# A change to a kernel

A Trainium2 kernel in raw Bass. Each change is traced through the code before it is run; then its result is given, and at the end why.

## The inputs

From the reference program:

~~~python
kernel_name = 'mk_dlrm_tower_d1_rec_r8_15f584'
~~~

The reference program's inputs, by name, type and shape:

~~~text
dense_ctx: float32 [512, 16]
ids: int32 [512, 32]
tbl_0: float32 [1000, 256]
tbl_1: float32 [12500, 256]
tbl_2: float32 [1250, 256]
tbl_3: float32 [1250, 256]
tbl_4: float32 [1250, 256]
tbl_5: float32 [1000, 256]
tbl_6: float32 [12500, 256]
tbl_7: float32 [12500, 256]
tbl_8: float32 [1000, 256]
tbl_9: float32 [1000, 256]
tbl_10: float32 [1250, 256]
tbl_11: float32 [1250, 256]
tbl_12: float32 [12500, 256]
tbl_13: float32 [1000, 256]
tbl_14: float32 [1250, 256]
tbl_15: float32 [12500, 256]
tbl_16: float32 [12500, 256]
tbl_17: float32 [1000, 256]
tbl_18: float32 [1250, 256]
tbl_19: float32 [1000, 256]
tbl_20: float32 [12500, 256]
tbl_21: float32 [12500, 256]
tbl_22: float32 [1000, 256]
tbl_23: float32 [1250, 256]
tbl_24: float32 [1250, 256]
tbl_25: float32 [1000, 256]
tbl_26: float32 [1250, 256]
tbl_27: float32 [1000, 256]
tbl_28: float32 [1000, 256]
tbl_29: float32 [1000, 256]
tbl_30: float32 [1000, 256]
tbl_31: float32 [1250, 256]
W_top1: float32 [512, 512]
b_top1: float32 [512]
W_top2: float32 [512, 256]
b_top2: float32 [256]
W_top3: float32 [256, 1]
~~~

## The kernel

This version passes the check below. Lines that stand in the diff are not repeated here, as marked.

~~~python
from contextlib import ExitStack
import numpy as np
import concourse.bass as bass
from concourse import mybir
F32 = mybir.dt.float32
F32R = mybir.dt.float32r
I32 = mybir.dt.int32
ALU = mybir.AluOpType
ACT = mybir.ActivationFunctionType
P = 128
Q = 32
QUADS = P // Q
N_FIELDS = 32
LOOKED_UP = 4, 8
PER_GATHER = 4
SAMPLES = P // PER_GATHER
GROUP = QUADS
GROUPS = SAMPLES // GROUP
HALF_BATCHES = 8
HALF = HALF_BATCHES * SAMPLES
GATHERS = [(N_FIELDS - n) // PER_GATHER for n in LOOKED_UP]
FILLS = [(n + 1) // 2 for n in GATHERS]
BLOCK = 128
# ... lines 24 to 51 stand in the diff
    B = out.shape[1]
    NB = B // BLOCK
    NM = NB * BATCHES
# ... lines 55 to 68 stand in the diff
        def sem(name):
            return ctx.enter_context(nc.semaphore(name))
        ids_sb = sb("ids_sb", [P, CHUNKS + 2 * NG], I32)
        chunk_rows_sb = ids_sb[:, 0:CHUNKS].bitcast(F32)
# ... lines 73 to 85 stand in the diff
        w1_sb = sb("w1_sb", [P, JJ, H1])
        w2_sb = sb("w2_sb", [P, N1, H2])
        w3_sb = sb("w3_sb", [P, N2])
        b1_sb = sb("b1_sb", [P, N1])
        b2_sb = sb("b2_sb", [P, N2])
# ... lines 91 to 109 stand in the diff
        biases_in = sem("biases_in")
        ident_zeroed = sem("ident_zeroed")
        ident_set = sem("ident_set")
        ids_ready = sem("ids_ready")
        high_ready = sem("high_ready")
        low_ready = sem("low_ready")
        one_hot_ready = sem("one_hot_ready")
        chunk_used = sem("chunk_used")
        found_kept = sem("found_kept")
        gathered = [sem(f"gathered{n}") for n in range(ROWS)]
        transposed = sem("transposed")
        xt_act = sem("xt_act")
        xt_dve = sem("xt_dve")
        kept_act = sem("kept_act")
        kept_dve = sem("kept_dve")
        dots_done = sem("dots_done")
        moved_act = sem("moved_act")
        moved_dve = sem("moved_dve")
        l1_done = sem("l1_done")
        h1_ready = sem("h1_ready")
        l2_done = sem("l2_done")
        h2_ready = sem("h2_ready")
        l3_done = sem("l3_done")
        y_ready = sem("y_ready")
        stored = sem("stored")
        def half_of(n):
            return n // HALF_BATCHES
        def first_fill(n):
            return sum(FILLS[half_of(m)] for m in range(n))
        def batch_fill(f):
            n = next(m for m in range(NM) if f < first_fill(m + 1))
            return n, f - first_fill(n)
        def fill_gathers(f):
            n, u = batch_fill(f)
# ... lines 144 to 150 stand in the diff
        def fill_parts(f):
# ... lines 152 to 173 stand in the diff
            b, at = v // UNIT, s * Q + v % UNIT * UNIT * GROUPS
            first, number = batches[0], len(batches)
            bank, u = dots_place(v * UNIT + first)
            for q in range(QUADS):
                skip = int(q == 0)
# ... lines 179 to 184 stand in the diff
            sp.dma_start(ids_sb[:], ids).then_inc(ids_in, 16)
# ... lines 186 to 222 stand in the diff
                load_dense(b)
            sp.wait_ge(y_ready, NB)
            sp.dma_start(out, y[:]).then_inc(stored, 16)
            sp.wait_ge(stored, 16)
        @block.gpsimd
        def _(pool):
            nc.gpsimd.memset(ident[:], 0.0).then_inc(ident_zeroed, 1)
            pool.wait_ge(ident_zeroed, 1)
            nc.gpsimd.affine_select(out=ident[:], in_=ident[:], compare_op=ALU.not_equal, fill=1.0, base=0,
                                    pattern=[[-1, P]], channel_multiplier=1).then_inc(ident_set, 1)
            pool.wait_ge(ids_ready, 1)
            for f in range(NF):
                if fill_gathers(f)[-1] >= ROWS:
                    pool.wait_ge(transposed, next(e for e in range(f) if fill_gathers(f)[-1] - ROWS in fill_gathers(e)) + 1)
                for i in fill_gathers(f):
                    nc.gpsimd.indirect_dma_start(
                        rows[:, i % ROWS, :], None, table, bass.IndirectOffsetOnAxis(ap=row_ids[:, i:i + 1], axis=0)
                    ).then_inc(gathered[i % ROWS], 16)
        @block.vector
        def _(dve):
            nc.vector.memset(pairs[0:Q, :, 0, :], 0.0).then_inc(no_pairs_zeroed, 1)
            dve.wait_ge(ids_in, 16)
# ... lines 245 to 269 stand in the diff
            def move(v, quads, batches=range(UNIT)):
                dve.wait_ge(dots_done, v * UNIT + batches[-1] + 1)
                if v % UNIT == 0 and v // UNIT >= 2:
                    dve.wait_ge(l1_done, N1 * (v // UNIT - 1))
                for s in quads:
                    for to, source in moves(v, s, batches):
                        done = nc.vector.tensor_copy(to, source)
# ... lines 277 to 320 stand in the diff
                    act.wait_ge(transposed, f + 1)
# ... lines 322 to 328 stand in the diff
            def move(v, quads, batches=range(UNIT)):
                act.wait_ge(dots_done, v * UNIT + batches[-1] + 1)
                if v % UNIT == 0 and v // UNIT >= 2:
                    act.wait_ge(l1_done, N1 * (v // UNIT - 1))
                for s in quads:
                    for to, source in moves(v, s, batches):
                        done = nc.scalar.copy(to, source)
                done.then_inc(moved_act, 1)
            def relu1(b, of, chunks):
                act.wait_ge(l1_done, b * N1 + chunks[-1] + 1)
                if b:
                    act.wait_ge(l2_done, b * N2)
                for k in chunks:
                    nc.scalar.activation(h1[:, k, :], of[k], ACT.Relu, bias=b1_sb[:, k:k + 1]).then_inc(h1_ready, 1)
            def relu2(b, of, chunks):
                act.wait_ge(l2_done, b * N2 + chunks[-1] + 1)
                for k in chunks:
                    nc.scalar.activation(h2[:, k, :], of[k], ACT.Relu, bias=b2_sb[:, k:k + 1]).then_inc(h2_ready, 1)
            def keep_y(b, of):
                act.wait_ge(l3_done, b + 1)
                nc.scalar.copy(y[:, b * BLOCK:(b + 1) * BLOCK], of).then_inc(y_ready, 1)
# ... lines 350 to 410 stand in the diff
                for t, i in enumerate(fill_gathers(f)):
# ... lines 412 to 421 stand in the diff
                    pe.wait_ge(xt_act, on_act)
                    if on_dve:
                        pe.wait_ge(xt_dve, on_dve)
                    if n % 2:
                        pe.wait_ge(kept_dve, n // 2 + 1)
                    else:
                        pe.wait_ge(kept_act, n // 2 + 1)
                    if n % UNIT == 0 and v >= 2 or n == NM - 1:
                        unit = v - 2 if n < NM - 1 else v - 1
                        pe.wait_ge(moved_act, unit + 1)
                        pe.wait_ge(moved_dve, unit + 1)
                bank, u = dots_place(n)
                for g in groups:
                    for c in range(DC):
                        for s in range(GROUP):
                            x = xt[:, n % KEEP, c, g * GROUP + s, :]
                            done = nc.tensor.matmul(dots_ps[bank][Q * s:Q * (s + 1), u, g, :], x, x,
                                                    start=(c == 0), stop=(c == DC - 1))
                if groups[-1] == GROUPS - 1:
                    done.then_inc(dots_done, 1)
            def layer1(b, n, columns, to):
                for j in columns:
                    done = nc.tensor.matmul(to, w1_sb[:, j, n * P:(n + 1) * P], pairs[:, b % 2, j, :],
                                            start=(j == 0), stop=(j == JJ - 1))
                if columns[-1] == JJ - 1:
                    done.then_inc(l1_done, 1)
            def pairs_complete(b):
                moved = UNIT * (b + 1) + (b == NB - 1)
                pe.wait_ge(moved_dve, moved)
                pe.wait_ge(moved_act, moved)
                pe.wait_ge(dense_in, 16 * (b + 1))
            def layer1_half(b, i):
                if i == 0:
# ... lines 455 to 462 stand in the diff
            def layer2(n, k, to):
                done = nc.tensor.matmul(to[n], w2_sb[:, k, n * P:(n + 1) * P], h1[:, k, :],
                                        start=(k == 0), stop=(k == N1 - 1))
                if k == N1 - 1:
                    done.then_inc(l2_done, 1)
            def layer3(b, to):
                pe.wait_ge(h2_ready, N2 * (b + 1))
                for k in range(N2):
# ... lines 471 to 510 stand in the diff
                        layer2(n, k - 1, last_l2_ps)
            layer3(b, last_l3_ps)
def kernel(**inputs):
    import concourse.bacc as bacc
    from concourse.bass_utils import run_bass_kernel_spmd
    a = {k: np.asarray(v) for k, v in inputs.items()}
    ids, dense = a["ids"], a["dense_ctx"]
    B, F = ids.shape
    nb, nm = B // BLOCK, B // SAMPLES
    tables = [a[f"tbl_{f}"] for f in range(F)]
    by_size = sorted(range(F), key=lambda f: -tables[f].shape[0])
    most, least = max(LOOKED_UP), min(LOOKED_UP)
    order = sorted(by_size[:F - most]) + sorted(by_size[F - most:F - least]) + sorted(by_size[F - least:])
    looked_up = order[F - least:] + order[F - most:F - least]
    samples = np.arange(B).reshape(nb, GROUP, BATCHES, GROUPS).transpose(0, 2, 3, 1).reshape(nm, SAMPLES)
    ids_m = ids[samples]
    gathered = order[:F - least]
    first_row = np.cumsum([0] + [tables[f].shape[0] for f in gathered[:-1]]).astype(np.int32)
    places = [(m, t * PER_GATHER) for m in range(nm) for t in range(GATHERS[m // HALF_BATCHES])]
    per_gather = np.stack([ids_m[m][:, gathered[t:t + PER_GATHER]].reshape(P) for m, t in places], axis=1)
    base = np.stack([np.tile(first_row[t:t + PER_GATHER], SAMPLES) for m, t in places], axis=1)
    chunks = 8
    n_rows = tables[looked_up[0]].shape[0]
    kr = P
    assert n_rows <= kr * chunks and all(tables[f].shape[0] == n_rows for f in looked_up)
    filled = [np.pad(tables[f], ((0, kr * chunks - n_rows), (0, 0))) for f in looked_up]
    chunk_rows = np.arange(kr * chunks, dtype=np.float32).reshape(kr, chunks)
    W1 = a["W_top1"]
    H1 = W1.shape[1]
    row_of = np.zeros((F, F), np.int64)
    iu, ju = np.triu_indices(F, k=1)
    row_of[iu, ju] = row_of[ju, iu] = np.arange(len(iu))
    i, j = np.nonzero(np.triu(np.ones((F, F), np.int64), k=1))
    w1 = np.zeros((QUADS, Q, JJ, H1), W1.dtype)
    w1[j // JJ, i, j % JJ] = W1[row_of[np.array(order)[i], np.array(order)[j]]]
    w1[0, 0:dense.shape[1], 0] = W1[len(iu):]
    arrays = {
        "table": np.concatenate([tables[f] for f in gathered], axis=0),
        "ids": np.concatenate([chunk_rows.view(np.int32), per_gather, base], axis=1),
        "small_tables": np.stack([t.reshape(kr, chunks, -1) for t in filled]),
        "small_ids": ids_m[:, :, looked_up].reshape(B, most).T[None],
        "dense": dense.T,
        "w1": w1.reshape(P, JJ, H1),
        "b1": a["b_top1"].reshape(-1, P).T,
        "w2": a["W_top2"].reshape(H1 // P, P, -1).transpose(1, 0, 2),
        "b2": a["b_top2"].reshape(-1, P).T,
        "w3": a["W_top3"].reshape(-1, P).T,
    }
    arrays = {k: np.ascontiguousarray(v) for k, v in arrays.items()}
    nc = bacc.Bacc("TRN2", target_bir_lowering=False, num_devices=1)
    args = [nc.dram_tensor(k, v.shape, mybir.dt.from_np(v.dtype), kind="ExternalInput").ap() for k, v in arrays.items()]
    args.append(nc.dram_tensor("out", (1, B), F32, kind="ExternalOutput").ap())
    build_tower(nc, *args)
    got = run_bass_kernel_spmd(nc, [arrays], core_ids=[0]).results[0]["out"]
    return got.reshape(B, 1)
~~~

## The check

Each version is built for the chip and then run in the instruction-level simulator with its race detector on. The run must end, and the outputs must be finite and agree with the reference within bounds. A version can fail by a data race, a semaphore race, a deadlock, NaN or inf, wrong values, a read of memory that it has not written, or a refusal by the build. The simulator fills memory that was never written with NaN and refuses most reads of bytes that still belong to an earlier tile.

## Change 1, to the kernel above

~~~diff
--- before.py
+++ after.py
@@ -24,28 +24,25 @@
 BATCHES = BLOCK // SAMPLES
 UNIT = 2
 JJ = N_FIELDS // QUADS
-KEEP = 5
+KEEP = 7
 ROWS = 28
-TABLES = 4
-VISIT_IDS = 4
+TABLES = 2
+TABLE_IDS = 4
 ONE_HOTS = 8
 AHEAD = 4
-DVE_QUADS = 3
 LAST_QUADS = range(2), range(2, QUADS)
-FILL_BEHIND = [2, 4, 6, 7, 9, 11, 13, 15]
-EARLY = len(FILL_BEHIND)
-TWOS_AT = [1, 2] * 10 + [1, 1]
-DOTS_AT = [*range(0, 24, 2), *range(24, 32), 33, 34, 36, 37, 39, 40, 42, 43, 45, 46]
-MOVES_AT = {7: 0, 15: 1, 23: 2, 28: 3, 32: 4, 38: 5, 44: 6}
-FIRST_HALF_AT = 47
-LAYER1_AT = {24: (0, [0]), 25: (0, [1, 2]), 26: (0, [3]), 27: (0, [4]), 28: (0, [5]), 29: (0, [6, 7]),
-             30: (1, [0]), 31: (1, [1]), 32: (1, [2]), 33: (1, [3]), 34: (1, [4]), 35: (1, [5, 6]), 36: (1, [7]),
-             40: (2, [0]), 41: (2, [1, 2, 3]), 42: (2, [4]), 43: (2, [5]), 44: (2, [6, 7])}
-RELU1_AT = {30: 0, 37: 1, 45: 2}
-LAYER2_AT = {32: 0, 38: 1, 46: 2}
-RELU2_AT = {33: 0, 39: 1, 47: 2}
-LAYER3_AT = {34: 0, 40: 1}
-KEEP_AT = {35: 0, 41: 1}
+FILLS_BEHIND = {2: (0, 1), 4: (2, 3), 6: (4, 5), 8: (6, 7), 10: (8, 9), 12: (10, 11), 14: (12, 13)}
+EARLY = 14
+ROUND_FILLS = 3
+LEAD_DOTS = [[0], [2], [4], [6], [8], [10], [13], [15], [17], [19], [21], [23], [25], [27, 28]]
+TRAIL_DOTS = [[1], [3], [5], [7], [9], [11, 12], [14], [16], [18], [20], [22], [24], [26], [29]]
+ROUNDS = len(LEAD_DOTS)
+TWOS_IN = [3, 3, 3, 3, 2, 2] + [0] * (ROUNDS - 6)
+LAYER1_IN = {5: (0, [0]), 6: (0, [1, 2, 3, 4]), 7: (0, [5, 6, 7]), 8: (1, [0, 1]), 9: (1, [2, 3, 4]),
+             10: (1, [5, 6, 7]), 12: (2, [0, 1, 2, 3]), 13: (2, [4, 5, 6, 7])}
+LAYER2_IN = {8: 0, 11: 1}
+LAYER3_IN = {9: 0, 12: 1}
+MOVES_IN = {2: 0, 4: 1, 6: 2, 7: 3, 9: 4, 11: 5, 13: 6}
 def build_tower(nc, table, ids, small_tables, small_ids, dense, w1, b1, w2, b2, w3, out):
     D = table.shape[1]
     DC = D // P
@@ -55,14 +52,12 @@
     H1, H2 = w1.shape[2], w2.shape[2]
     N1, N2 = H1 // P, H2 // P
     KR, CHUNKS = small_tables.shape[1:3]
-    VISITS = sum(LOOKED_UP)
-    TWOS = VISITS * CHUNKS // 2
+    TWOS = LOOKED_UP[1] * CHUNKS // 2
     FIRST_TWOS = LOOKED_UP[0] * CHUNKS // 2
     NG = sum(GATHERS) * HALF_BATCHES
     NF = sum(FILLS) * HALF_BATCHES
     assert DC == 2 and KR == P and N_FIELDS == Q and NM == 2 * HALF_BATCHES
-    assert LOOKED_UP[0] == TABLES and LOOKED_UP[1] == 2 * TABLES and FILL_BEHIND[-1] < FIRST_TWOS
-    assert sum(TWOS_AT) == TWOS - FIRST_TWOS and len(DOTS_AT) == 2 * (NM - 1)
+    assert sum(TWOS_IN) == TWOS - FIRST_TWOS and NF == EARLY + ROUNDS * ROUND_FILLS
     with ExitStack() as ctx:
         def sb(name, shape, dt=F32):
             return ctx.enter_context(nc.sbuf_tensor(name, shape, dt))
@@ -73,13 +68,13 @@
         gather_ids = ids_sb[:, CHUNKS:].rearrange("p (h i) -> p h i", h=2)
         row_ids = sb("row_ids", [P, NG], I32)
         ident = sb("ident", [P, P])
-        visit_ids_sb = sb("visit_ids_sb", [KR, VISIT_IDS, HALF], I32)
+        small_ids_sb = sb("small_ids_sb", [KR, TABLE_IDS, B], I32)
         with nc.sbuf_tensor("low", [KR, TABLES, CHUNKS, D], F32R) as low:
             pass
         small_sb = sb("small_sb", [KR, TABLES, CHUNKS, D])
         high = sb("high", [KR, TABLES, CHUNKS, D], F32R)
-        one_hot = sb("one_hot", [KR, ONE_HOTS, HALF], F32R)
-        kept = [sb(f"kept{h}", [P, DC, HALF, LOOKED_UP[h]]) for h in range(2)]
+        one_hot = sb("one_hot", [KR, ONE_HOTS, B], F32R)
+        kept = sb("kept", [P, DC, B, LOOKED_UP[1]])
         rows = sb("rows", [P, ROWS, D])
         xt = sb("xt", [P, KEEP, DC, SAMPLES, N_FIELDS])
         pairs = sb("pairs", [P, 2, JJ, BLOCK])
@@ -91,19 +86,19 @@
         h1 = sb("h1", [P, N1, BLOCK])
         h2 = sb("h2", [P, N2, BLOCK])
         y = sb("y", [1, B])
-        xt_ps = [ctx.enter_context(nc.psum_tensor(f"xt_ps{n}", [P, 512], F32)) for n in range(2)]
-        banks = [ctx.enter_context(nc.psum_tensor(f"bank{n}", [P, 512], F32)) for n in range(6)]
-        found_ps = [[bank[:, 0:HALF] for bank in banks[0:2]], [bank[:, 0:HALF] for bank in banks[2:4]]]
-        dots_ps = [bank[:].rearrange("p (u g j) -> p u g j", u=UNIT, g=GROUPS) for bank in banks[4:6]]
-        l1_ps = [[bank[:, n * BLOCK:(n + 1) * BLOCK] for n in range(N1)] for bank in banks[0:2]]
-        l2_ps = [banks[2][:, n * BLOCK:(n + 1) * BLOCK] for n in range(N2)]
-        l3_ps = banks[2][0:1, N2 * BLOCK:(N2 + 1) * BLOCK]
-        last_l1_ps = [bank[:, 0:BLOCK] for bank in (*xt_ps, banks[1], banks[3])]
-        last_l2_ps = [bank[:, 0:BLOCK] for bank in (banks[0], banks[5])]
-        last_l3_ps = banks[4][0:1, 0:BLOCK]
+        xt_ps = [ctx.enter_context(nc.psum_tensor(f"xt_ps{n}", [P, 512], F32)) for n in range(3)]
+        banks = [ctx.enter_context(nc.psum_tensor(f"bank{n}", [P, 512], F32)) for n in range(5)]
+        found_ps = banks[0:2]
+        dots_ps = [bank[:].rearrange("p (u g j) -> p u g j", u=UNIT, g=GROUPS) for bank in banks[2:4]]
+        l1_ps = [[bank[:, n * BLOCK:(n + 1) * BLOCK] for n in range(N1)] for bank in (banks[4], banks[0])]
+        l2_ps = [banks[1][:, n * BLOCK:(n + 1) * BLOCK] for n in range(N2)]
+        l3_ps = banks[1][0:1, N2 * BLOCK:(N2 + 1) * BLOCK]
+        last_l1_ps = [bank[:, 0:BLOCK] for bank in (*xt_ps, banks[0])]
+        last_l2_ps = [bank[:, 0:BLOCK] for bank in (banks[4], banks[3])]
+        last_l3_ps = banks[2][0:1, 0:BLOCK]
         ids_in = sem("ids_in")
         small_in = [[sem(f"small_in{k}_{c}") for c in range(0, CHUNKS, 2)] for k in range(TABLES)]
-        visit_ids_in = [sem(f"visit_ids_in{v}") for v in range(VISIT_IDS)]
+        small_ids_in = [sem(f"small_ids_in{k}") for k in range(TABLE_IDS)]
         no_pairs_zeroed = sem("no_pairs_zeroed")
         dense_in = sem("dense_in")
         weights_in = sem("weights_in")
@@ -144,7 +139,7 @@
             first = sum(GATHERS[half_of(m)] for m in range(n))
             return range(first + 2 * u, first + min(2 * u + 2, GATHERS[half_of(n)]))
         def by_dve(f):
-            return f >= EARLY and f % 2 == 1
+            return f >= EARLY and f % 3 == 0
         def moved_fills(f):
             on_dve = sum(by_dve(g) for g in range(f + 1))
             return f + 1 - on_dve, on_dve
@@ -152,22 +147,22 @@
             n, u = batch_fill(f)
             at, fields = 2 * PER_GATHER * u, PER_GATHER * len(fill_gathers(f))
             to = xt[:, n % KEEP, :, :, at:at + fields]
-            bank = xt_ps[f % 2][:, 0:DC * SAMPLES * fields]
+            bank = xt_ps[f % 3][:, 0:DC * SAMPLES * fields]
             return (to.rearrange("d c s (t f) -> d (c s) t f", f=PER_GATHER),
                     bank.rearrange("d (t r f) -> d r t f", r=DC * SAMPLES, f=PER_GATHER))
         def kept_parts(n):
-            h, at = half_of(n), n % HALF_BATCHES * SAMPLES
-            return xt[:, n % KEEP, :, :, N_FIELDS - LOOKED_UP[h]:], kept[h][:, :, at:at + SAMPLES, :]
-        def table_of(v):
-            return v if v < LOOKED_UP[0] else v - LOOKED_UP[0]
-        def new_two(two):
-            v = 2 * two // CHUNKS
-            if v < LOOKED_UP[0]:
-                return two
-            return two - FIRST_TWOS if table_of(v) >= LOOKED_UP[0] else None
-        def twos_at(at):
-            first = FIRST_TWOS + sum(TWOS_AT[:at])
-            return range(first, first + sum(TWOS_AT[at:at + 1]))
+            fields = LOOKED_UP[half_of(n)]
+            return (xt[:, n % KEEP, :, :, N_FIELDS - fields:],
+                    kept[:, :, n * SAMPLES:(n + 1) * SAMPLES, LOOKED_UP[1] - fields:])
+        def looked_up_for(k):
+            return slice(0, B) if k < LOOKED_UP[0] else slice(HALF, B)
+        def kept_at(k):
+            return (k - LOOKED_UP[0]) % LOOKED_UP[1]
+        def twos_in(r):
+            first = FIRST_TWOS + sum(TWOS_IN[:r])
+            return range(first, first + sum(TWOS_IN[r:r + 1]))
+        def fills_in(r):
+            return range(EARLY + r * ROUND_FILLS, EARLY + (r + 1) * ROUND_FILLS)
         def dots_place(n):
             return (n // UNIT % 2, n % UNIT) if n < NM - 1 else (0, 0)
         def moves(v, s, batches=range(UNIT)):
@@ -179,6 +174,10 @@
                 to = pairs[Q * q:Q * (q + 1), b % 2, skip:, at + first * GROUPS:at + (first + number) * GROUPS]
                 source = dots_ps[bank][Q * s:Q * (s + 1), u:u + number, :, q * JJ + skip:(q + 1) * JJ]
                 yield to.rearrange("i j (u g) -> i j u g", g=GROUPS), source.rearrange("i u g j -> i j u g")
+        def dve_quads(v):
+            return range(2 if v < 3 else 3)
+        def act_quads(v):
+            return range(len(dve_quads(v)), QUADS)
         block = ctx.enter_context(nc.Block())
         @block.sync
         def _(sp):
@@ -186,37 +185,27 @@
             def load_dense(b):
                 sp.dma_start(pairs[0:dense.shape[0], b % 2, 0, :],
                              dense[:, b * BLOCK:(b + 1) * BLOCK]).then_inc(dense_in, 16)
-            def load_visit_ids(v):
-                h, k = int(v >= LOOKED_UP[0]), table_of(v)
-                if v >= VISIT_IDS:
-                    sp.wait_ge(one_hot_ready, (v - VISIT_IDS + 1) * CHUNKS)
-                sp.dma_start(visit_ids_sb[:, v % VISIT_IDS, :],
-                             small_ids[:, k, h * HALF:(h + 1) * HALF].to_broadcast([KR, HALF])
-                             ).then_inc(visit_ids_in[v % VISIT_IDS], 16)
-            def load_table(k):
+            for k in range(LOOKED_UP[1]):
+                if k >= TABLE_IDS:
+                    sp.wait_ge(one_hot_ready, (k - TABLE_IDS + 1) * CHUNKS)
+                if k:
+                    of = looked_up_for(k)
+                    sp.dma_start(small_ids_sb[:, k % TABLE_IDS, of], small_ids[:, k, of].to_broadcast([KR, of.stop - of.start])
+                                 ).then_inc(small_ids_in[k % TABLE_IDS], 16)
                 for c in range(0, CHUNKS, 2):
                     if k >= TABLES:
-                        sp.wait_ge(chunk_used, k * CHUNKS + c + 2)
+                        sp.wait_ge(chunk_used, (k - TABLES) * CHUNKS + c + 2)
                     sp.dma_start(small_sb[:, k % TABLES, c:c + 2, :],
                                  small_tables[k][:, c:c + 2, :]).then_inc(small_in[k % TABLES][c // 2], 16)
-            for k in range(TABLES):
-                if k:
-                    load_visit_ids(k)
-                load_table(k)
-            for to, source in ((b1_sb, b1), (b2_sb, b2), (w3_sb, w3)):
-                sp.dma_start(to[:], source).then_inc(biases_in, 16)
-            sp.wait_ge(no_pairs_zeroed, 1)
-            load_dense(0)
-            load_dense(1)
-            for k in range(TABLES):
-                load_visit_ids(LOOKED_UP[0] + k)
-            for k in range(TABLES, 2 * TABLES):
-                load_table(k)
-                load_visit_ids(LOOKED_UP[0] + k)
-                if k == TABLES:
-                    for j in range(JJ):
-                        sp.dma_start(w1_sb[:, j, :], w1[:, j, :]).then_inc(weights_in, 16)
-                    sp.dma_start(w2_sb[:], w2).then_inc(weights_in, 16)
+                if k == 1:
+                    for to, source in ((b1_sb, b1), (b2_sb, b2), (w3_sb, w3)):
+                        sp.dma_start(to[:], source).then_inc(biases_in, 16)
+                    sp.wait_ge(no_pairs_zeroed, 1)
+                    load_dense(0)
+                    load_dense(1)
+            for j in range(JJ):
+                sp.dma_start(w1_sb[:, j, :], w1[:, j, :]).then_inc(weights_in, 16)
+            sp.dma_start(w2_sb[:], w2).then_inc(weights_in, 16)
             for b in range(2, NB):
                 sp.wait_ge(l1_done, N1 * (b - 1))
                 sp.wait_ge(dense_in, 16 * b)
@@ -245,25 +234,25 @@
             nc.vector.tensor_tensor(row_ids[:], gather_ids[:, 0, :], gather_ids[:, 1, :], ALU.add).then_inc(ids_ready, 1)
             def prepare(two):
                 for i in range(2 * two, 2 * two + 2):
-                    v, c = divmod(i, CHUNKS)
+                    k, c = divmod(i, CHUNKS)
                     if c == 0:
-                        dve.wait_ge(visit_ids_in[v % VISIT_IDS], 16 * (v // VISIT_IDS + 1))
+                        dve.wait_ge(small_ids_in[k % TABLE_IDS], 16 * (k // TABLE_IDS + 1))
                     if i >= ONE_HOTS:
                         dve.wait_ge(chunk_used, i - ONE_HOTS + 1)
-                    nc.vector.tensor_scalar(one_hot[:, i % ONE_HOTS, :], visit_ids_sb[:, v % VISIT_IDS, :],
+                    of = looked_up_for(k)
+                    nc.vector.tensor_scalar(one_hot[:, i % ONE_HOTS, of], small_ids_sb[:, k % TABLE_IDS, of],
                                             chunk_rows_sb[:, c:c + 1], None, ALU.is_equal).then_inc(one_hot_ready, 1)
-                if new_two(two) is not None:
-                    dve.wait_ge(high_ready, new_two(two) + 1)
-                    k = table_of(v) % TABLES
-                    nc.vector.tensor_tensor(low[:, k, c - 1:c + 1, :], small_sb[:, k, c - 1:c + 1, :],
-                                            high[:, k, c - 1:c + 1, :], ALU.subtract).then_inc(low_ready, 1)
+                dve.wait_ge(high_ready, two + 1)
+                k %= TABLES
+                nc.vector.tensor_tensor(low[:, k, c - 1:c + 1, :], small_sb[:, k, c - 1:c + 1, :],
+                                        high[:, k, c - 1:c + 1, :], ALU.subtract).then_inc(low_ready, 1)
             def take_xt(f):
                 if by_dve(f):
                     dve.wait_ge(transposed, f + 1)
                     nc.vector.tensor_copy(*fill_parts(f)).then_inc(xt_dve, 1)
             def take_kept(n):
                 if n % 2:
-                    dve.wait_ge(found_kept, sum(LOOKED_UP[:half_of(n) + 1]))
+                    dve.wait_ge(found_kept, LOOKED_UP[half_of(n)])
                     if n >= KEEP:
                         dve.wait_ge(dots_done, n - KEEP + 1)
                     nc.vector.tensor_copy(*kept_parts(n)).then_inc(kept_dve, 1)
@@ -277,44 +266,45 @@
                 done.then_inc(moved_dve, 1)
             for two in range(FIRST_TWOS):
                 prepare(two)
-            for two in twos_at(0):
+            for two in twos_in(0):
                 prepare(two)
-            for n in range(batch_fill(EARLY)[0]):
+            for n in range(2):
                 take_kept(n)
-            for at in range(NF - EARLY):
-                n, u = batch_fill(EARLY + at)
-                take_xt(EARLY + at)
-                for two in twos_at(at + 1):
+            for r in range(ROUNDS):
+                if r in MOVES_IN:
+                    move(MOVES_IN[r], dve_quads(MOVES_IN[r]))
+                for two in twos_in(r + 1):
                     prepare(two)
-                if u == 1:
-                    take_kept(n)
-                if at in MOVES_AT:
-                    move(MOVES_AT[at], range(DVE_QUADS))
-                if at == FIRST_HALF_AT:
-                    move(NM // UNIT - 1, range(DVE_QUADS), range(1))
+                take_kept(r + 2)
+                if r == ROUNDS - 1:
+                    move(NM // UNIT - 1, LAST_QUADS[0], range(1))
+                for f in fills_in(r):
+                    take_xt(f)
             move(NM // UNIT - 1, LAST_QUADS[0], range(1, UNIT))
             dve.wait_ge(biases_in, 48)
+            dve.wait_ge(l2_done, (NB - 1) * N2)
+            for k in range(N2):
+                nc.vector.tensor_scalar(h2[:, k, :], l2_ps[k], b2_sb[:, k:k + 1], 0.0,
+                                        ALU.add, ALU.max).then_inc(h2_ready, 1)
             dve.wait_ge(l2_done, NB * N2)
             nc.vector.tensor_scalar(h2[:, N2 - 1, :], last_l2_ps[N2 - 1], b2_sb[:, N2 - 1:N2], 0.0,
                                     ALU.add, ALU.max).then_inc(h2_ready, 1)
         @block.scalar
         def _(act):
-            act.dma_start(visit_ids_sb[:, 0, :],
-                          small_ids[:, 0, 0:HALF].to_broadcast([KR, HALF])).then_inc(visit_ids_in[0], 16)
+            act.dma_start(small_ids_sb[:, 0, :], small_ids[:, 0, :].to_broadcast([KR, B])).then_inc(small_ids_in[0], 16)
             def prepare(two):
-                if new_two(two) is not None:
-                    v, c = divmod(2 * two, CHUNKS)
-                    k = table_of(v)
+                if two < TWOS:
+                    k, c = divmod(2 * two, CHUNKS)
                     act.wait_ge(small_in[k % TABLES][c // 2], 16 * (k // TABLES + 1))
                     k %= TABLES
                     nc.scalar.copy(high[:, k, c:c + 2, :], small_sb[:, k, c:c + 2, :]).then_inc(high_ready, 1)
             def keep_found(two):
                 if 2 * (two + 1) % CHUNKS == 0:
-                    v, h = 2 * two // CHUNKS, int(two >= FIRST_TWOS)
-                    act.wait_ge(chunk_used, (v + 1) * CHUNKS)
-                    at = (table_of(v) - LOOKED_UP[0]) % LOOKED_UP[h]
+                    k = 2 * two // CHUNKS
+                    act.wait_ge(chunk_used, (k + 1) * CHUNKS)
+                    of = looked_up_for(k)
                     for c in range(DC):
-                        last = nc.scalar.copy(kept[h][:, c, :, at], found_ps[v % 2][c])
+                        last = nc.scalar.copy(kept[:, c, of, kept_at(k)], found_ps[c][:, of])
                     last.then_inc(found_kept, 1)
             def take_xt(f):
                 if not by_dve(f):
@@ -322,7 +312,7 @@
                     nc.scalar.copy(*fill_parts(f)).then_inc(xt_act, 1)
             def take_kept(n):
                 if n % 2 == 0:
-                    act.wait_ge(found_kept, sum(LOOKED_UP[:half_of(n) + 1]))
+                    act.wait_ge(found_kept, LOOKED_UP[half_of(n)])
                     if n >= KEEP:
                         act.wait_ge(dots_done, n - KEEP + 1)
                     nc.scalar.copy(*kept_parts(n)).then_inc(kept_act, 1)
@@ -350,61 +340,61 @@
             for two in range(AHEAD):
                 prepare(two)
             for two in range(FIRST_TWOS):
-                if two + AHEAD < FIRST_TWOS:
-                    prepare(two + AHEAD)
+                prepare(two + AHEAD)
                 keep_found(two)
-                if two in FILL_BEHIND:
-                    take_xt(FILL_BEHIND.index(two))
-            for n in range(batch_fill(EARLY)[0]):
+                for f in FILLS_BEHIND.get(two, ()):
+                    take_xt(f)
+            for n in range(2):
                 take_kept(n)
             act.wait_ge(biases_in, 48)
-            for at in range(NF - EARLY):
-                n, u = batch_fill(EARLY + at)
-                take_xt(EARLY + at)
-                for two in twos_at(at):
+            for r in range(ROUNDS):
+                if r in MOVES_IN:
+                    move(MOVES_IN[r], act_quads(MOVES_IN[r]))
+                for two in twos_in(r):
+                    prepare(two + AHEAD)
                     keep_found(two)
-                for two in twos_at(at + 2):
-                    prepare(two)
-                if u == 1:
-                    take_kept(n)
-                if at in RELU1_AT:
-                    relu1(RELU1_AT[at], l1_ps[RELU1_AT[at] % 2], range(N1))
-                if at in RELU2_AT:
-                    relu2(RELU2_AT[at], l2_ps, range(N2))
-                if at in KEEP_AT:
-                    keep_y(KEEP_AT[at], l3_ps)
-                if at in MOVES_AT:
-                    move(MOVES_AT[at], range(DVE_QUADS, QUADS))
-                if at == FIRST_HALF_AT:
-                    move(NM // UNIT - 1, range(DVE_QUADS, QUADS), range(1))
+                take_kept(r + 2)
+                if r in LAYER2_IN:
+                    relu2(LAYER2_IN[r], l2_ps, range(N2))
+                if r in LAYER3_IN:
+                    keep_y(LAYER3_IN[r], l3_ps)
+                if r in LAYER1_IN and LAYER1_IN[r][1][-1] == 2 * N1 - 1:
+                    b = LAYER1_IN[r][0]
+                    relu1(b, l1_ps[b % 2], range(N1))
+                if r == ROUNDS - 1:
+                    move(NM // UNIT - 1, LAST_QUADS[1], range(1))
+                for f in fills_in(r):
+                    take_xt(f)
             move(NM // UNIT - 1, LAST_QUADS[1], range(1, UNIT))
-            keep_y(NB - 2, l3_ps)
             for k in range(N1):
                 relu1(NB - 1, last_l1_ps, [k])
+                if k == 1:
+                    keep_y(NB - 2, l3_ps)
             relu2(NB - 1, last_l2_ps, range(N2 - 1))
             keep_y(NB - 1, last_l3_ps)
         @block.tensor
         def _(pe):
             def look_up(two):
                 for i in range(2 * two, 2 * two + 2):
-                    v, c = divmod(i, CHUNKS)
-                    if c == 0 and v >= 2:
-                        pe.wait_ge(found_kept, v - 1)
+                    k, c = divmod(i, CHUNKS)
+                    if c == 0 and k:
+                        pe.wait_ge(found_kept, k)
                     pe.wait_ge(one_hot_ready, i + 1)
-                    if i % 2 == 0 and new_two(two) is not None:
-                        pe.wait_ge(high_ready, new_two(two) + 1)
-                        pe.wait_ge(low_ready, new_two(two) + 1)
+                    if i % 2 == 0:
+                        pe.wait_ge(high_ready, two + 1)
+                        pe.wait_ge(low_ready, two + 1)
+                    of = looked_up_for(k)
                     for part in (high, low):
                         for d in range(DC):
                             last = nc.tensor.matmul(
-                                found_ps[v % 2][d], part[:, table_of(v) % TABLES, c, d * P:(d + 1) * P],
-                                one_hot[:, i % ONE_HOTS, :],
+                                found_ps[d][:, of], part[:, k % TABLES, c, d * P:(d + 1) * P],
+                                one_hot[:, i % ONE_HOTS, of],
                                 start=(c == 0 and part is high), stop=(c == CHUNKS - 1 and part is low))
                     last.then_inc(chunk_used, 1)
             def fill(f):
-                if f >= 2:
-                    on_act, on_dve = moved_fills(f - 2)
-                    if by_dve(f - 2):
+                if f >= 3:
+                    on_act, on_dve = moved_fills(f - 3)
+                    if by_dve(f - 3):
                         pe.wait_ge(xt_dve, on_dve)
                     else:
                         pe.wait_ge(xt_act, on_act)
@@ -412,10 +402,12 @@
                     pe.wait_ge(gathered[i % ROWS], 16 * (i // ROWS + 1))
                     for c in range(DC):
                         at = (DC * t + c) * P
-                        last = nc.tensor.transpose(xt_ps[f % 2][:, at:at + P],
+                        last = nc.tensor.transpose(xt_ps[f % 3][:, at:at + P],
                                                    rows[:, i % ROWS, c * P:(c + 1) * P], ident[:])
                 last.then_inc(transposed, 1)
-            def dots(n, groups):
+            def dots(half):
+                n, h = divmod(half, 2)
+                groups = range(h * GROUPS // 2, (h + 1) * GROUPS // 2)
                 v = n // UNIT
                 if groups[0] == 0:
                     on_act, on_dve = moved_fills(first_fill(n + 1) - 1)
@@ -455,8 +447,8 @@
                     pairs_complete(b)
                     if b == 0:
                         pe.wait_ge(weights_in, 16 * (JJ + 1))
-                    if b < 2:
-                        pe.wait_ge(found_kept, VISITS)
+                    if b == 1:
+                        pe.wait_ge(found_kept, LOOKED_UP[1])
                     if b >= 2:
                         pe.wait_ge(h1_ready, N1 * (b - 1))
                 layer1(b, i // 2, range(i % 2 * JJ // 2, (i % 2 + 1) * JJ // 2), l1_ps[b % 2][i // 2])
@@ -471,40 +463,45 @@
                     last = nc.tensor.matmul(to, w3_sb[:, k:k + 1], h2[:, k, :], start=(k == 0), stop=(k == N2 - 1))
                 last.then_inc(l3_done, 1)
             pe.wait_ge(ident_set, 1)
+            def layer2_of(b):
+                pe.wait_ge(h1_ready, N1 * (b + 1))
+                if b:
+                    pe.wait_ge(y_ready, b)
+                for n in range(N2):
+                    for k in range(N1):
+                        layer2(n, k, l2_ps)
             for two in range(FIRST_TWOS):
                 look_up(two)
-                if two in FILL_BEHIND:
-                    fill(FILL_BEHIND.index(two))
-            for at in range(NF - EARLY):
-                fill(EARLY + at)
-                for two in twos_at(at):
+                for f in FILLS_BEHIND.get(two, ()):
+                    fill(f)
+            for r in range(ROUNDS):
+                for half in LEAD_DOTS[r]:
+                    dots(half)
+                for two in twos_in(r):
                     look_up(two)
-                if at in DOTS_AT:
-                    n, h = divmod(DOTS_AT.index(at), 2)
-                    dots(n, range(h * GROUPS // 2, (h + 1) * GROUPS // 2))
-                if at in LAYER2_AT:
-                    b = LAYER2_AT[at]
-                    pe.wait_ge(h1_ready, N1 * (b + 1))
-                    if b:
-                        pe.wait_ge(y_ready, b)
-                    for n in range(N2):
-                        for k in range(N1):
-                            layer2(n, k, l2_ps)
-                if at in LAYER3_AT:
-                    layer3(LAYER3_AT[at], l3_ps)
-                if at in LAYER1_AT:
-                    b, halves = LAYER1_AT[at]
+                if r in LAYER2_IN:
+                    layer2_of(LAYER2_IN[r])
+                if r in LAYER3_IN:
+                    layer3(LAYER3_IN[r], l3_ps)
+                if r in LAYER1_IN:
+                    b, halves = LAYER1_IN[r]
                     for i in halves:
                         layer1_half(b, i)
+                for half in TRAIL_DOTS[r]:
+                    dots(half)
+                for f in fills_in(r):
+                    fill(f)
             b = NB - 1
-            dots(NM - 1, range(GROUPS))
-            layer3(b - 1, l3_ps)
+            for half in (2 * NM - 2, 2 * NM - 1):
+                dots(half)
+            layer2_of(b - 1)
             pairs_complete(b)
             pe.wait_ge(h1_ready, N1 * b)
-            pe.wait_ge(y_ready, b)
             for k in range(N1 + 1):
                 if k < N1:
                     layer1(b, k, range(JJ), last_l1_ps[k])
+                if k == 2:
+                    layer3(b - 1, l3_ps)
                 if k:
                     pe.wait_ge(h1_ready, b * N1 + k)
                     for n in range(N2):
~~~

### Trace

1. The hunks in order.
 - Constants: KEEP 5→7, TABLES 4→2, rounds replace the per-fill schedule.
 - Derived counts and asserts.
 - SBUF: `small_ids_sb`, `one_hot` and `kept` span B; `small_sb`, `high`, `low` hold two tables.
 - PSUM: three `xt_ps`, five `banks`, every role reassigned; `small_ids_in`.
 - `by_dve`, `fill_parts`, `kept_parts`, `looked_up_for`, `kept_at`, quad splits.
 - SP: loads per table, weights last.
 - DVE: `prepare`, rounds, relu of block 2.
 - ACT: `prepare`, `keep_found`, rounds, later `keep_y(NB - 2)`.
 - PE: `look_up`, `fill` over three banks, half dots, `layer2_of`, tail.

2. Sizes. The assert gives NM=16, so B=512, NB=4; GATHERS=[7,6], FILLS=[4,3], NF=56, NG=104. `EARLY + ROUNDS * ROUND_FILLS` = 14+42 = 56. TWOS=32, FIRST_TWOS=16, and TWOS_IN sums to 16. LEAD and TRAIL hold halves 0 to 29 once each, in order; the tail adds 30 and 31. N1=4, N2=2 follow from the `last_*` lists.

3. Does SBUF still fit? With `low` sharing the space of `small_sb`, bytes per partition: ids 864, row_ids 416, ident 512, small_ids 8192, small 16384, high 16384, one_hot 16384, kept 32768, rows 28672, xt 57344, pairs 8192, w1 16384, w2 4096, w3 and biases 32, h1 2048, h2 1024, y 2048. Sum 211744. The Trainium skill's SBUF page gives about 208 KiB usable, about 212,800, so about 1,100 remain; alignment of three tiny tensors costs under 100. It fits, narrowly. PSUM is 3+5 = 8 banks.

4. Are the field columns right? Lookup k=0..3 covers all B and lands at `(k - 4) % 8` = 4..7; k=4..7 covers 256:512 and lands at 0..3. Host `looked_up` lists the last four fields first, then the previous four. `kept_parts` reads 4: for n<8 and 0: for n≥8. These agree. A first-half read (samples below 256, columns 4:) shares no element with writes for k≥4 (samples from 256), so waiting for `found_kept` 4 suffices.

5. Lookup slots. SP reloads table slot k%2 after `chunk_used >= (k-2)*8+c+2`. That PE progress covers the ACT read, the DVE low write and both matmul reads of those chunks. Its first increment was already observed, so 16*(k//2+1) is unambiguous. Ids slot k%4 waits `one_hot_ready >= (k-3)*8`. The one-hot slot waits `chunk_used >= i-7`. Single-buffered `found_ps` is guarded by `found_kept >= k` at c=0. A 512-column fp32 output is exactly one bank, and `start` occurs once per bank per table.

6. Can lookups deadlock? ACT at two=8 prepares 12 (k=3, c=0), whose load needs `chunk_used` 10, reached by PE at two 4. DVE prepares 16 to 18 before round 0: i=37 needs `chunk_used` 30 (PE two 14) and `high_ready` 19 (ACT at two 14). Round 0 prepares 19 to 21: i=43 needs 36, and PE has 38 after its round-0 lookups, which precede its fills. Round 3 prepares 28 and 29: i=59 needs 52, and PE round 3 gives 56; ACT prepares 29 at two=25 in round 3. No wait points at later work. Weights follow the k=7 loads, whose last needs `chunk_used` 48; PE has 50 after round 2, before layer 1 in round 5.

7. Fills. PE fill f waits for the take of f-3, matching banks f%3. Early: fills 8 and 9 at two 10 need 5 and 6, which ACT takes at twos 6 and 8. Later, fills of round r need the takes of round r-1. DVE takes only bank 0, ACT banks 1 and 2. For f=15 on DVE after f=12 on ACT, PE's wait for 12 separates them.

8. `take_xt` has no wait on `dots_done`. Can it overwrite an xt slot still in use? Batch 7 reuses slot 0, and its first fill 28 is at the end of round 4, after half 9 on PE. For n≥8 the three fills are in round n-2; n=15 is round 13, after half 29, while batch 8's last half 17 is round 8. `transposed` comes after those dots on PE, and the TensorE page says matmuls start and complete in order. `take_kept(n)` itself waits `dots_done >= n-6`. Closed.

9. Are inputs ready for dots? n=6 ends at fill 27 (round 4), half 12 in round 5; n=7 ends round 5, half 14 round 6; n=8 ends round 6, half 16 round 7; n=14 ends round 12, half 28 in LEAD 13. `take_kept(r + 2)` handles n=14 in round 12.

10. Moves. Half 8 (LEAD 4) needs move 0 (round 2, `dots_done` 2 from half 3 in round 1). Half 20 (round 9) needs move 3 (round 7, half 15 in LEAD 7). Half 28 needs six moves; move 5 is round 11, after half 23 in LEAD 11. Move 6 needs half 27 in LEAD 13. The extra move of batch 14 precedes the round-13 takes and waits `dots_done` 15, from half 29 in TRAIL 13, ahead of PE's fills. No cycle. ACT and DVE quads are disjoint, so the PSUM page's bank × quadrant rule holds. Total moves are 9, as `pairs_complete(3)` asks.

11. Bank reuse. Block 0 layer 1 uses fresh banks[4]; block 1 uses banks[0] after `found_kept` 8; block 2 reuses banks[4] after `h1_ready` 4. `layer2_of(0)` in round 8 writes banks[1], a lookup bank, before block 1's explicit wait. Is it ordered after `keep_found`? Half 16 in TRAIL 7 waits `kept_act` 5, and ACT increments that only after waiting `found_kept` 8. It is.

12. MLP chain. relu1(0) is round 7, layer 2 round 8, layer 3 and keep_y round 9, relu1(1) round 10, layer 2 of block 1 round 11, layer 3 round 12, relu1(2) round 13. ACT's relu1(2) needs `l2_done` 4, from round 11. Each consumer follows its producer.

13. Tail. `layer2_of(2)` waits `h1_ready` 12 and `y_ready` 2. DVE waits `l2_done` 6, then raises `h2_ready` 4 to 6; h2's previous reader, layer 3 of block 1, is earlier on PE. Could ACT's block-3 relu2 count towards that 6? It waits `l2_done` 7, which PE raises after layer 3 of block 2. At k=2 PE issues that layer 3 before waiting `h1_ready` 14; ACT runs relu1 k=1, then keep_y on `l3_done` 3, then k=2. No cycle. `last_l1_ps` uses the xt banks (all takes awaited by batch 15's dots) and banks[0] (`h1_ready` 12). Banks 3 and 2, for the last layers 2 and 3, are free after nine moves; banks[4] after relu1(2).

14. Operand legality: DVE's new `tensor_scalar` has one PSUM tensor and an SBUF pointer scalar, with fp32 output to SBUF. `no_pairs_zeroed` still precedes the dense loads.

15. No fault was found. The riskiest new access is `layer2_of(0)` on banks[1], closed by `act.wait_ge(found_kept, LOOKED_UP[half_of(n)])` through `kept_act`. The residual risk is the SBUF margin of about 1.1 KiB and the hand-made schedule. The forecast is a pass.

Verdict before the run: it passes the check (chance of passing: 85 in 100).

### Result

The version passed the check. It also gave the right result on a Trainium2 chip.

## Why change 1 passed

A near version deadlocked:

~~~text
DeadlockException: Deadlock detected!
simulate(): machine quiescent with 42 timeline(s) still parked — deadlock:
  core 0 I-1146: parked on SemWait { wait: SyncWait { sync_type: semaphore, id: 165, ant_name: Some("l3_done"), wait_mode: sem_ge_imm, wait_value: Some(3), wait_reg: None }, receive_overhead_ns: 8 }
  core 0 I-142: parked on SemWait { wait: SyncWait { sync_type: semaphore, id: 166, ant_name: Some("y_ready"), wait_mode: sem_ge_imm, wait_value: Some(4), wait_reg: None }, receive_overhead_ns: 0 }
[cut]
~~~

From that version to this one:

~~~diff
--- before.py
+++ after.py
@@ -367,7 +367,8 @@
                     take_xt(f)
             move(NM // UNIT - 1, LAST_QUADS[1], range(1, UNIT))
-            keep_y(NB - 2, l3_ps)
             for k in range(N1):
                 relu1(NB - 1, last_l1_ps, [k])
+                if k == 1:
+                    keep_y(NB - 2, l3_ps)
             relu2(NB - 1, last_l2_ps, range(N2 - 1))
             keep_y(NB - 1, last_l3_ps)
~~~

The place most easily broken is the tail, where ACT and PE each wait for the other. PE now issues `layer3(b - 1, l3_ps)` under `if k == 2:` inside its last loop. At k=1 PE has already waited for `h1_ready` at 3*4+1 = 13, which only ACT's `relu1` for chunk 0 of block 3 can supply.

The near version had `keep_y(NB - 2, l3_ps)` before ACT's loop. ACT then waited for `l3_done` 3 before chunk 0, while PE waited for `h1_ready` 13 before the layer 3 that raises `l3_done` to 3. The message shows a wait on `l3_done` 3, likely this one. The wait on `y_ready` 4 is likely SP's final `sp.wait_ge(y_ready, NB)`, a consequence.

The line that keeps it right is `if k == 1:` around `keep_y`. ACT first raises `h1_ready` to 14, so PE passes 13 and reaches layer 3. That matmul needs `h2_ready` 6, supplied by DVE's new `tensor_scalar` pair after `l2_done` 6, which depends on neither loop. Only after layer 3 does PE wait for 14, which ACT supplies before its own wait on `l3_done`. The rule comes from the code: in-order streams must not each place the other's producer behind their own wait.

The trace in hindsight. The forecast was right. Step 13 decided it: "At k=2 PE issues that layer 3 before waiting `h1_ready` 14", with ACT's order relu k=1, `keep_y`, k=2. Recounting gives 3*4+2 = 14 and `l3_done` 3, as stated. The step leaves out the earlier wait for 13, which is the one that catches the near version; its conclusion still holds, because ACT's chunk 0 comes before `keep_y`. The result settles the doubts of step 15 about space and the hand-made schedule for the simulator; the separate chip run gave the right result too. Step 15 ranked another access as riskiest, but the tail order was tested.

To carry over. When a final-layer matmul moves into a loop that waits per chunk on another engine, find the last such wait before it and check that the other engine supplies that count before it waits on the matmul's result.
